# A change to a kernel

A Trainium2 kernel in raw Bass. Each change is traced through the code before it is run; then its result is given, and at the end why.

## The inputs

From the reference program:

~~~python
kernel_name = 'mk_gps_d2_gnn_r8_9a125d'
~~~

The reference program's inputs, by name, type and shape:

~~~text
x: float32 [384, 1024]
src: int32 [6144]
dst: int32 [6144]
edge_type_5: int32 [6144]
L0_gnn_edge_type_weights: float32 [4]
L0_gnn_wq: float32 [1024, 1024]
L0_gnn_bq: float32 [1024]
L0_gnn_wk: float32 [1024, 1024]
L0_gnn_bk: float32 [1024]
L0_gnn_wv: float32 [1024, 1024]
L0_gnn_bv: float32 [1024]
L0_gnn_wiq: float32 [1024, 1024]
L0_gnn_biq: float32 [1024]
L0_gnn_wik: float32 [1024, 1024]
L0_gnn_bik: float32 [1024]
L0_gnn_wiv: float32 [1024, 1024]
L0_gnn_biv: float32 [1024]
L0_gnn_wo: float32 [1024, 1024]
L0_gnn_bo: float32 [1024]
L0_mix_Wq: float32 [1024, 512]
L0_mix_Wk: float32 [1024, 512]
L0_mix_Wv: float32 [1024, 512]
L0_mix_Wo: float32 [512, 1024]
L0_mix_bo: float32 [1024]
L0_ffn_w1: float32 [512, 1024]
L0_ffn_b1: float32 [512]
L0_ffn_w2: float32 [1024, 512]
L0_ffn_b2: float32 [1024]
L1_gnn_W1: float32 [1024, 512]
L1_gnn_b1: float32 [512]
L1_gnn_Wg: float32 [4, 1024, 1]
L1_gnn_bg: float32 [4, 1]
L1_mix_Wq: float32 [1024, 1024]
L1_mix_bq: float32 [1024]
L1_mix_Wk: float32 [1024, 1024]
L1_mix_bk: float32 [1024]
L1_mix_Wv: float32 [1024, 1024]
L1_mix_bv: float32 [1024]
L1_mix_Wp: float32 [1024, 1024]
L1_mix_bp: float32 [1024]
L1_ffn_gate_W: float32 [1024, 8]
L1_ffn_W1: float32 [8, 1024, 256]
L1_ffn_b1: float32 [8, 256]
L1_ffn_W2: float32 [8, 256, 1024]
L1_ffn_b2: float32 [8, 1024]
~~~

## The kernel

This version passes the check below. Parts that the changes do not touch are left out, as marked.

~~~python
import concourse.bass as bass
from concourse import mybir
import math
from contextlib import ExitStack
F32 = mybir.dt.float32
F32R = mybir.dt.float32r
BF16 = mybir.dt.bfloat16
F16 = mybir.dt.float16
I32 = mybir.dt.int32
U32 = mybir.dt.uint32
ALU = mybir.AluOpType
ACT = mybir.ActivationFunctionType
X = mybir.AxisListType.X
P = 128
N = 384
NT = N // P
D = 1024
KD = D // P
# ... lines 19 to 21 left out
E = 6144
EC = E // P
NTYPE = 4
HOPS = 4
EXPERTS, EHID = 8, 256
HALF = 512
EPS = 1e-5
# ... lines 29 to 37 stand in the diff
ROWS = {}
_at = 0
for _n, _l in (("biv", D), ("bo", D), ("mix_bo", D), ("ffn_b1", HID), ("ffn_b2", D), ("gnn_b1", HID),
# ... lines 41 to 50 left out
COLS = {"v1": 0, "q1": 8, "k1": 16, "q2": 24, "k2": 32, "e1": 40}
def schedule():
    steps, units = [], []
    def unit(name, i):
        steps.append(("unit", len(units), name, i))
        units.append((name, i))
    def run(name, a, b):
# ... lines 58 to 81 stand in the diff
    run("q1", 0, 2)
    steps.append(("mix0_kT", (0, 1)))
    run("q1", 2, 3)
    steps.append(("mix0_kT", (2,)))
    run("q1", 3, 4)
    steps.append(("mix0_context",))
    run("q1", 4, 6)
    steps.append(("mix0_qT", (0, 1)))
    run("q1", 6, 7)
    steps.append(("mix0_qT", (2, 3)))
    run("q1", 7, 8)
# ... lines 93 to 99 stand in the diff
    steps.append(("scores", 0))
    steps.append(("scores", 1))
    steps.append(("exps", 0))
# ... lines 103 to 155 left out
    after = {1: [("hop_dot", 0)], 3: [("hop_row", 0), ("hop_mul", 0)], 4: [("hop_msg", 0), *exps("q", 0, 0)],
             5: [*exps("q", 0, 1), *ends("q", 0, 0)], 6: [("hop_sum", 0), *exps("q", 0, 2), *ends("q", 0, 1), ("hop_dot", 1)],
             7: ends("q", 0, 2), 8: [("hop_row", 1), *exps("k", 0, 0), ("hop_mul", 1)],
             9: [("hop_msg", 1), *exps("k", 0, 1), *ends("k", 0, 0)],
             10: [("queries", 0), *exps("k", 0, 2), *ends("k", 0, 1)],
             11: [("hop_sum", 1), ("queries", 1), *ends("k", 0, 2)], 12: [("hop_dot", 2)],
# ... lines 162 to 211 left out
    steps = list(steps)
# ... lines 213 to 232 left out
def plan_banks():
    uses, fulls, where = [0] * 8, [0] * 8, {}
    def product(name, bank, unit=None):
        uses[bank] += 1
        if unit is None:
            fulls[bank] += 1
            where[name] = (bank, uses[bank], None, fulls[bank])
        else:
            where[name] = (bank, uses[bank], "unit", unit + 1)
    single = group = 0
    for s in STEPS:
        kind = s[0]
        if kind == "unit":
# ... lines 246 to 252 stand in the diff
                    product(f"{name}.{i}", i % 6 if name == "e1" else single % 6, u)
                    single += 1
            else:
                per = NODE_MAJOR[name][1]
                if i % per == 0:
                    for t in range(NT):
                        b = {("wo", 0): (0, 6, 1), ("e2", 0): (4, 5, 0), ("e2", 8): (1, 2, 3)}.get((name, i), tuple(range(
# ... lines 260 to 276 stand in the diff
            for k in range(2 * s[1], 2 * s[1] + 2):
                product(f"y.{k}", 6 + k % 2)
        elif kind == "degree":
            product("degree", 7)
        elif kind == "norm":
            product("norm", 7)
        elif kind == "mix0_kT":
            for t in s[1]:
                product(f"kn.{t}", 6 + t % 2)
        elif kind == "mix0_context":
            product("mix_context", 7)
        elif kind == "mix0_qT":
            for j in s[1]:
                product(f"qT.{j}", 6 + j % 2)
# ... lines 291 to 342 left out
def gps_kernel(nc, weights, x_in, edges, rows, cols, tiny, w1_in, w2_in, gate_in, eb2_in, out):
    with ExitStack() as ctx:
        def sem(name):
            return ctx.enter_context(nc.semaphore(name))
        base = (nc.sbuf_base + 63) // 64 * 64
        fence = ctx.enter_context(nc.sbuf_tensor("fence", [P, (nc.sbuf_usable_end - nc.sbuf_base) // 4 - 16], F32))
        del fence
        def at(name, shape, dt, kib):
            return nc.alloc_sbuf_tensor_at(name, shape, dt, offset=base + int(kib * 1024))
        XA, R0, R1, R2, R3, AT, MASK, CNT, RAWS, HIS, LOS, ROWS_AT, SMALL = (
# ... lines 353 to 358 left out
        mask = at("mask", [P, NT, N], F32, MASK)
        count = at("count", [P, NT, N], F32, CNT)
        def pair(name, chunks, width, kib):
            return at(name, [P, 2, chunks, width], F32R, kib)
        TT = {"xn1": pair("xn1T", KD, N, R0), "v1": pair("v1T", KD, N, R1), "q1": pair("q1T", KD, N, R1),
              "k1": pair("k1T", KD, N, R3), "o": pair("oT", KD, N, R0), "mixo": pair("mixoT", KH, N, XA),
# ... lines 365 to 391 stand in the diff
        kcat = at("kcat", [P, 2, 2, N], F32R, AT + 6)
        prob = at("prob", [P, 2, NT, N], F32, AT + 12)
# ... lines 394 to 399 left out
        mkn = at("mkn", [P, 2, NT, HID], F32R, R3)
        mvn = at("mvn", [P, 2, NT, HID], F32R, R3 + 12)
        base1 = at("base1", [P, NT, D], F32, R1)
        base2 = at("base2", [P, NT, D], F32, R1 + 12)
        w1r = at("w1r", [P, KD * HID], F32, R2)
# ... lines 405 to 449 left out
        ones = at("ones", [P, P], F32, SMALL + 0.75)
# ... lines 451 to 453 left out
        w8 = at("w8", [P, 3, 4], F32, SMALL + 1.625)
        stats = at("stats", [P, NT, 2, 6], F32, SMALL + 1.6875)
        mv = at("mv", [P, NT, 2], F32, SMALL + 1.875)
# ... lines 457 to 461 left out
        shift = at("shift", [P, 2, NT], F32, SMALL + 3.5)
        dis = at("dis", [P, 2, NT], F32, SMALL + 2.0625)
        top1 = at("top1", [P, 2, NT], F32, SMALL + 2.125)
        rsum = at("rsum", [P, 2, NT], F32, SMALL + 2.1875)
        nmax = at("nmax", [P, 2, NT], F32, SMALL + 2.25)
        mk_s = at("mk_s", [P, 3, KH], F32, SMALL + 2.3125)
        h8 = at("h8", [P, NT, 8], F32, SMALL + 2.375)
        q_s = at("q_s", [P, 8, NT], F32, SMALL + 2.5)
        w_s = at("w_s", [P, 2, 2], F32, SMALL + 2.625)
        aij = at("aij", [P, 2, NT], F32, SMALL + 2.6875)
        den = at("den", [P, 6], F32, SMALL + 2.75)
        k8 = at("k8", [P, NT, 8], F32, SMALL + 2.8125)
        span = at("span", [P, 2, 2, NT], F32, SMALL + 2.9375)
# ... lines 475 to 482 stand in the diff
        raw_landed = [sem(f"raw_landed{r}") for r in range(RAW)]
        hi_split = sem("hi_split")
        unit_split = sem("unit_split")
        unit_done = sem("unit_done")
        act_hi = sem("act_hi")
        row_landed = [sem(f"row_landed{r}") for r in range(ROW_SLOTS)]
        x_landed = sem("x_landed")
        bo_added, b2_landed, x1_added, bp_added = (sem(n) for n in ("bo_added", "b2_landed", "x1_added", "bp_added"))
        x_tile = [sem(f"x_tile{t}") for t in range(NT)]
# ... lines 492 to 503 stand in the diff
        v_ones = sem("v_ones")
        node_split = sem("node_split")
# ... lines 506 to 534 left out
        def out_of(name):
            return bank[WHERE[name][0]]
        def wait_bank(pe, name):
            b, n, _, _ = WHERE[name]
            if n > 1:
                pe.wait_ge(bank_emptied[b], n - 1)
        def wait_full(eng, name):
            b, _, by, n = WHERE[name]
            eng.wait_ge(unit_done if by else bank_full[b], n)
        def full(ins, name):
            ins.then_inc(bank_full[WHERE[name][0]], 1)
        def wait_emptied(eng, name):
            b, n, _, _ = WHERE[name]
            eng.wait_ge(bank_emptied[b], n)
        def emptied(ins, name):
            ins.then_inc(bank_emptied[WHERE[name][0]], 1)
# ... lines 551 to 574 left out
        def _(sp):
            sp.dma_start(edge_i[:], edges).then_inc(edges_landed, 16)
# ... lines 577 to 587 left out
            for s in STEPS:
                if s[0] == "unit":
# ... lines 590 to 602 left out
                    if (name, i) == ("g1", 1):
                        load_row("wg0", lambda: wait_emptied(sp, "v2.1.2"))
# ... lines 605 to 638 left out
        def _(pool):
            pn = [0]
            def link(ins):
                pn[0] += 1
                ins.then_inc(p_chain, 1)
                pool.wait_ge(p_chain, pn[0])
            link(pool.memset(minus_round[:], -ROUND))
            pool.memset(minus_half[:], -0.5).then_inc(consts, 1)
            link(pool.memset(ident[:], 0.0))
            link(pool.affine_select(out=ident[:], in_=ident[:], compare_op=ALU.not_equal, fill=1.0, base=0,
                                    pattern=[[-1, P]], channel_multiplier=1))
# ... lines 650 to 664 stand in the diff
            def norm_power():
                for t in range(NT):
                    pool.wait_ge(ln_stats, NT * lns[0] + t + 1)
                    ins = pool.tensor_tensor(rstd[:, t:t + 1], var[:, t:t + 1], minus_half[:, 0:1], ALU.pow)
                    if lns[0] in (0, 2) and t < NT - 1:
                        link(ins)
                        ins = pool.tensor_scalar(shift[:, 1, t:t + 1], mv[:, t, 0:1], rstd[:, t:t + 1], -1.0, ALU.mult, ALU.mult)
                    ins.then_inc(ln_rstd, 1)
                lns[0] += 1
# ... lines 674 to 701 stand in the diff
                if s[0] == "in_stats":
                    t = s[1]
                    pool.wait_ge(in_var, t + 1)
                    link(pool.tensor_scalar(power_in[:, t:t + 1], mv[:, t, 1:2], 1.0 + EPS, EPS * EPS, ALU.mult, ALU.add))
# ... lines 706 to 712 left out
                if s[0] == "x_out":
# ... lines 714 to 716 left out
                    pool.tensor_scalar(shift[:, 1, t:t + 1], mv[:, t, 0:1], rstd[:, t:t + 1], -1.0, ALU.mult,
# ... lines 718 to 724 left out
                        own, other = slice(64 * r, 64 * r + 64), slice(64 - 64 * r, 128 - 64 * r)
                        pool.dma_start(f(kcat[other, r]), f(kcat[own, r])).then_inc(k_twice, 16)
# ... lines 727 to 736 stand in the diff
                        add_row("bo", t, base1).then_inc(bo_added, 16)
                    pool.wait_ge(bo_added, 16 * NT)
# ... lines 739 to 760 left out
                if s[0] == "gate":
# ... lines 762 to 764 left out
                    pool.tensor_copy(expert[:], expert_i[:]).then_inc(consts, 1)
# ... lines 766 to 768 left out
        def _(act):
# ... lines 770 to 797 left out
            def soft_exp(name, c, t):
# ... lines 799 to 804 left out
                for j in range(nh):
                    hs = slice(j * DH, (j + 1) * DH)
                    act.activation(dst[:, hs], src[:, hs], ACT.Exp, bias=h8[:, t, j:j + 1],
                                   accum_out=k8[:, t, j:j + 1]).then_inc(q_exp, 1)
            for t in range(NT - 1):
                act.wait_ge(ln_rstd, t + 1)
                act.activation(xn1[:, t], x_sb[:, t], ACT.Identity, bias=shift[:, 1, t:t + 1],
                               scale=rstd[:, t:t + 1]).then_inc(xn1_ready, 1)
            split_up_to(0)
            for s in EVAC_STEPS:
                kind = s[0]
# ... lines 816 to 822 stand in the diff
                    if s[1] == "xn4":
                        for t in range(NT - 1):
# ... lines 825 to 829 left out
                    for k in range(KD):
                        chunk_hi(s[1], k, f"{s[1]}.{k}")
                    if s[1] == "xn1":
# ... lines 833 to 838 left out
                if kind == "unit":
# ... lines 840 to 842 left out
                    if name in ("v1", "q1", "k1"):
                        if (name, i) == ("q1", 0):
                            wait_unit(act, "v2", 7)
# ... lines 846 to 857 left out
                    if name == "mk":
                        act.wait_ge(mk_max, i + 1)
                        emptied(act.activation(ekT[:, i], out_of(f"mk.{i}")[:, 0:N], ACT.Exp, bias=mk_s[:, 0, i:i + 1],
                                               accum_out=mk_s[:, 1, i:i + 1]), f"mk.{i}")
                    if name in NODE_MAJOR and i % NODE_MAJOR[name][1] == NODE_MAJOR[name][1] - 1:
                        c = i // NODE_MAJOR[name][1]
                        for t in range(NT):
                            pr = f"{name}.{c}.{t}"
                            sl = slice(c * HALF, (c + 1) * HALF)
                            if name == "v2":
                                wait_emptied(act, pr)
                                hi_part(v2[:, 0, t, sl], v2f[:, t, sl])
                            if name == "v":
# ... lines 871 to 877 stand in the diff
                if kind in ("ahead", "ahead_hi"):
                    split_up_to(split[0])
# ... lines 880 to 907 left out
                if kind == "exps":
                    h = s[1]
                    act.wait_ge(s_max, h + 1)
                    for t in range(NT):
                        act.activation(prob[:, h % 2, t], prob[:, h % 2, t], ACT.Exp, scale=0.125,
                                       bias=nmax[:, h % 2, t:t + 1], accum_out=rsum[:, h % 2, t:t + 1]).then_inc(s_exp, 1)
# ... lines 914 to 921 left out
                if kind == "attend":
                    h = s[1]
                    hs = slice(64 * (h % 2), 64 * (h % 2) + 64)
                    if h == 0:
                        wait_unit(act, "k1", 7)
                    hi_part(TT["o"][hs, 0, h // 2], out_of(f"attend.{h}")[hs, 0:N], f"attend.{h}")
                if kind == "ffn_abs":
# ... lines 929 to 931 left out
                    act.activation(dst[:].rearrange("p a b -> p (a b)"), src[:], ACT.Abs,
                                   accum_out=w_s[:, 0, w:w + 1]).then_inc(w_abs, 1)
                if kind == "w_cast":
# ... lines 935 to 937 left out
                    act.wait_ge(consts, 7)
                    act.activation(dst[:].rearrange("p a b -> p (a b)"), src[:], ACT.Identity,
                                   bias=minus_round[:]).then_inc(w_quant, 1)
                if kind == "gelu_table":
                    act.wait_ge(consts, 7)
# ... lines 943 to 958 left out
                if kind == "square":
# ... lines 960 to 963 left out
                    act.activation(junk[:, 0:HID], hn[:, t], ACT.Square, accum_out=h_s[:, 0, t:t + 1]).then_inc(sq_ready, 1)
# ... lines 965 to 988 left out
                if kind == "hop_row":
# ... lines 990 to 992 left out
                    for t in range(NT):
                        ins = act.activation(msg[:, t], out_of(f"ai.{n}")[:, 0:N], ACT.Tanh, bias=aij[:, 1, t:t + 1])
# ... lines 995 to 1030 left out
        def _(dve):
            vn, hi, split, late = [0], [0], [0], []
            def link(ins):
                vn[0] += 1
                ins.then_inc(v_chain, 1)
                dve.wait_ge(v_chain, vn[0])
            def note(ins):
                vn[0] += 1
                ins.then_inc(v_chain, 1)
            def noted():
                dve.wait_ge(v_chain, vn[0])
            def lo_part(dst, src, hi_ap, name=None, col=None):
                hi[0] += 1
                dve.wait_ge(act_hi, hi[0])
                if col is None:
                    ins = dve.tensor_tensor(dst, src, f(hi_ap), ALU.subtract)
                else:
                    ins = dve.scalar_tensor_tensor(dst, src, bias[:, col:col + 1], f(hi_ap), ALU.add, ALU.subtract)
# ... lines 1049 to 1051 left out
            def split_unit(u):
                dve.wait_ge(hi_split, u + 1)
                dve.tensor_tensor(w_lo[:, u % RING], raw[:, u % RAW], f(w_hi[:, u % RING]),
                                  ALU.subtract).then_inc(unit_split, 1)
# ... lines 1056 to 1065 left out
            def tile_stats(t):
# ... lines 1067 to 1069 left out
                dve.tensor_scalar(var[:, t:t + 1], mv[:, t, 1:2], EPS, None, ALU.add).then_inc(ln_stats, 1)
# ... lines 1071 to 1092 left out
            def soft_end(name, c, t):
# ... lines 1094 to 1097 left out
                ins = dve.reciprocal(k8[:, t], k8[:, t])
# ... lines 1099 to 1112 left out
            def wo_out(c, t):
                pr = f"wo.{c}.{t}"
                sl = slice(c * HALF, (c + 1) * HALF)
                dve.wait_ge(base1_ready, 16 * NT)
                wait_full(dve, pr)
                emptied(dve.tensor_tensor_reduce(out=base1[:, t, sl], in0=out_of(pr)[:], in1=base1[:, t, sl],
                                                 scale=1.0, scalar=-3.0e38, op0=ALU.add, op1=ALU.max,
                                                 accum_out=span[:, 0, c, t:t + 1]), pr)
# ... lines 1121 to 1124 left out
            def expert_split(i):
                e = i // 2
                tile = TT["h_a"] if i < KD else TT["h_b"]
# ... lines 1128 to 1134 left out
                dve.tensor_tensor(tile[:, 1, i % KD], hf[:, i % 2], f(tile[:, 0, i % KD]), ALU.subtract).then_inc(h_scaled, 1)
            def dead_edges(q, first=0, end=4):
                pr = f"keys.{q}"
# ... lines 1138 to 1173 stand in the diff
                for c in range(2):
# ... lines 1175 to 1185 stand in the diff
                    if s[1] == 0:
# ... lines 1187 to 1197 stand in the diff
                        link(dve.tensor_tensor(w8[:, 2], w8[:, 2], w8[:, 0], ALU.add))
                        dve.tensor_scalar(w8[:, 2], w8[:, 2], 8.0, None, ALU.mult).then_inc(w8_ready, 1)
                        dve.wait_ge(w8_ready, 1)
                        link(dve.tensor_scalar(value[:], cls[:], 0.0, w8[:, 2, 0:1], ALU.is_equal, ALU.mult))
                        for k in range(1, NTYPE):
                            link(dve.tensor_scalar(chosen[:], cls[:], float(k), w8[:, 2, k:k + 1], ALU.is_equal, ALU.mult))
                            ins = dve.tensor_tensor(value[:], value[:], chosen[:], ALU.add)
                            if k == NTYPE - 1:
                                ins.then_inc(valued, 1)
                            else:
                                link(ins)
                if kind == "transpose":
                    for k in range(KD):
                        chunk_lo(s[1], k, f"{s[1]}.{k}")
                        if s[1] == "xn1" and k == 0:
                            split_up_to(0)
                    split_up_to(AHEAD - 1 if s[1] == "xn1" else late.pop())
# ... lines 1215 to 1232 stand in the diff
                if kind == "norm":
                    wait_full(dve, "norm")
                    for t in range(NT):
                        ins = dve.scalar_tensor_tensor(count[:, t], count[:, t], dis[:, 1, t:t + 1], out_of("norm")[:, 0:N],
                                                       ALU.mult, ALU.mult)
                        if t == NT - 1:
                            emptied(ins, "norm")
                if kind == "unit":
# ... lines 1241 to 1248 left out
                    if name in ("q2", "k2"):
                        for r in range(2):
# ... lines 1251 to 1253 left out
                            src, high, low = ((qcat[own, i % 2, r], qcat[other, i % 2, r]) if name == "q2" else
                                              (kcat[own, r, 0], kcat[own, r, 1])), None, None
                            high, low = src
                            ins = dve.scalar_tensor_tensor(low, out_of(f"{name}.{i}")[own, 0:N],
# ... lines 1258 to 1261 left out
                            elif name == "k2":
                                ins.then_inc(k_half, 1)
                    if (name, i) == ("q", 0):
                        wait_emptied(dve, f"ffn_o.{NT - 1}.1")
                        dve.memset(f(ctx1[:]), 0.0).then_inc(ctx_f, 1)
                        dve.tensor_copy(v_hi[:, :, :, P:P + 2].rearrange("p t j c -> p (t j) c"),
                                        ones[:, 0:2 * NT * KH].rearrange("p (j c) -> p j c", c=2)).then_inc(v_ones, 1)
                    if name == "mk":
                        wait_full(dve, f"mk.{i}")
                        dve.tensor_reduce(mk_s[:, 0, i:i + 1], out_of(f"mk.{i}")[:, 0:N], X, ALU.max,
                                          negate=True).then_inc(mk_max, 1)
                    if name in NODE_MAJOR and i % NODE_MAJOR[name][1] == NODE_MAJOR[name][1] - 1:
                        c = i // NODE_MAJOR[name][1]
                        sl = slice(c * HALF, (c + 1) * HALF)
                        if name in ("v2", "v"):
# ... lines 1277 to 1281 left out
                                emptied(dve.tensor_tensor(v2f[:, t, sl] if name == "v2" else vf[:, t], out_of(pr)[:],
                                                          row(rw, c * HALF, (c + 1) * HALF), ALU.add), pr)
                            for t in range(NT):
                                wait_emptied(dve, f"{name}.{c}.{t}")
                                if name == "v2":
                                    low, high, src = v2[:, 1, t, sl], v2[:, 0, t, sl], v2f[:, t, sl]
                                else:
                                    low, high, src = v_lo[:, t], v_hi[:, t, :, 0:P], vf[:, t].rearrange("p (j c) -> p j c", c=P)
                                lo_part(low, src, high).then_inc(node_split, 1)
# ... lines 1291 to 1323 left out
                if kind == "mix0_context":
                    wait_emptied(dve, "mk.3")
# ... lines 1326 to 1349 left out
                if kind == "scores":
                    h = s[1]
                    b = h % 2
                    if h == 0:
                        dve.wait_ge(mask_ready, 16)
# ... lines 1355 to 1386 left out
                if kind == "ffn_mean":
# ... lines 1388 to 1395 left out
                    dve.tensor_scalar(raw_w[:], raw_w[:], -1.0, ROUND, ALU.max, ALU.add).then_inc(w_unit, 1)
                if kind == "in_stats":
# ... lines 1398 to 1400 left out
                    dve.bn_aggr(mv[:, t], stats[:, t]).then_inc(in_var, 1)
# ... lines 1402 to 1415 left out
                if kind == "in_round":
                    t = s[1]
                    dve.wait_ge(in_nat, t + 1)
                    dve.tensor_scalar(xq[:, t], xn2[:, t], ROUND, ROUND, ALU.add, ALU.subtract).then_inc(in_quant, 1)
# ... lines 1420 to 1437 left out
                if kind == "h_round":
                    t = s[1]
                    dve.wait_ge(sq_ready, t + 1)
                    dve.tensor_scalar(hn[:, t], hn[:, t], h_s[:, 5, t:t + 1], ROUND, ALU.mult, ALU.add).then_inc(h_rounded, 1)
# ... lines 1442 to 1470 left out
                if kind == "hop_dot":
# ... lines 1472 to 1475 left out
                    for t in range(NT):
                        for j in range(2):
                            dve.wait_ge(v_chain, vn[0] - (t + j > 0))
                            note(dve.tensor_tensor_reduce(out=gjunk[:, j], in0=g[:, t], in1=row(f"wg{n}", j * HID, (j + 1) * HID),
                                                          scale=1.0, scalar=0.0, op0=ALU.mult, op1=ALU.add,
                                                          accum_out=aij[:, j, t:t + 1]))
                    noted()
                    dve.tensor_scalar(aij[:, 1], aij[:, 1], tiny_sb[:, 4 + n:5 + n], None, ALU.add).then_inc(aij_ready, 1)
                if kind == "hop_mul":
                    wait_emptied(dve, f"ai.{s[1]}")
                    dve.tensor_tensor(msg[:], msg[:], count[:], ALU.mult).then_inc(msg_f, 1)
# ... lines 1487 to 1502 left out
                if kind == "context":
                    dve.wait_ge(ctx_f, 1)
                    for b in range(2):
# ... lines 1506 to 1510 left out
                        for r in range(2):
                            hs = slice(64 * r, 64 * r + 64)
                            note(dve.tensor_tensor(ctx1[hs, 1, js, hs], src[hs, :, hs], f(ctx1[hs, 0, js, hs]), ALU.subtract))
                            ins = dve.tensor_tensor(ctx1[hs, 1, js, P + r], src[hs, :, P], f(ctx1[hs, 0, js, P + r]),
# ... lines 1515 to 1539 left out
                if kind == "gate_weights":
                    dve.wait_ge(gate_hi, 1)
                    dve.tensor_tensor(gate2[:, :, EXPERTS:2 * EXPERTS], gate[:].rearrange("p (k e) -> p k e", e=EXPERTS),
                                      f(gate2[:, :, 0:EXPERTS]), ALU.subtract).then_inc(gate_ready, 1)
# ... lines 1544 to 1548 left out
                if kind == "gate_pick":
                    link(dve.memset(cw[:], 0.0))
                    dve.wait_ge(consts, 8)
# ... lines 1552 to 1573 left out
                if kind == "gate_rows":
                    low = slice(64, 96)
# ... lines 1576 to 1579 left out
                if kind == "eb2":
                    dve.wait_ge(eb2_hi, 1)
                    low = slice(32, 64)
                    dve.tensor_tensor(eb2_parts[low], eb2[low], f(eb2_parts[low]), ALU.subtract).then_inc(eb2_ready, 1)
        @block.tensor
        def _(pe):
# ... lines 1586 to 1596 left out
            def transposes(name, srcs):
# ... lines 1598 to 1600 left out
                full(last, name)
            def spread(name, col):
                wait_bank(pe, name)
                for t in range(NT):
# ... lines 1605 to 1611 stand in the diff
                pr = f"keys.{q}"
                wait_bank(pe, pr)
                for j in range(4):
                    c = 4 * q + j
                    for h in range(2):
                        last = pe.matmul(out_of(pr)[:, j * P:(j + 1) * P], key_part[:, h, c:c + 1].to_broadcast([P, P]),
                                         ident_h[:], start=(h == 0), stop=(h == 1))
# ... lines 1619 to 1648 stand in the diff
                        elif k == 0:
                            pe.wait_ge(nat_ready, n + t + 1)
# ... lines 1651 to 1654 left out
                        if t == NT - 1:
                            full(last, pr)
                if kind == "transpose_y":
                    pe.wait_ge(y_ready, (NT + 1) * (s[1] // 2 + 1))
# ... lines 1659 to 1665 stand in the diff
                            last = pe.matmul(out_of("degree")[:, 2 * c:2 * c + 2], count[:, r, c * P:(c + 1) * P], ones[:, 0:2],
                                             start=(r == 0), stop=(r == NT - 1))
                    full(last, "degree")
                if kind == "norm":
                    pe.wait_ge(dis_ready, 1)
                    spread("norm", lambda t: dis[:, 1, t:t + 1])
# ... lines 1672 to 1770 left out
                if kind == "mix0_kT":
                    wait_emptied(pe, "mk.3")
                    for t in s[1]:
                        transposes(f"kn.{t}", [ekT[:, j, t * P:(t + 1) * P] for j in range(KH)])
                if kind == "mix0_context":
# ... lines 1776 to 1778 left out
                    wait_emptied(pe, "mv.0.2")
# ... lines 1780 to 2034 left out
~~~

## The check

Each version is built for the chip and then run in the instruction-level simulator with its race detector on. The run must end, and the outputs must be finite and agree with the reference within bounds. A version can fail by a data race, a semaphore race, a deadlock, NaN or inf, wrong values, a read of memory that it has not written, or a refusal by the build. The simulator fills memory that was never written with NaN and refuses most reads of bytes that still belong to an earlier tile.

## Change 1, to the kernel above

~~~diff
--- before.py
+++ after.py
@@ -29,9 +29,8 @@
 CLIP = 1e-5
 ROUND = 12582912.0
 NO_EDGE = -1.0e30
-FOLD, DIGIT = N // 2, 4096.0
+LATER = 4096.0
 GROUPS = EC // 4
-EARLY = 4
 LATE, BEHIND = 5, 9
 RAW, RING, AHEAD = 3, 4, 3
 TILED = RING
@@ -58,24 +57,13 @@
         for i in range(a, b):
             unit(name, i)
     steps.append(("transpose", "xn1"))
-    for i in range(GROUPS):
-        run("v1", i, i + 1) if i < KD else run("mk", i - KD, i - KD + 1)
-        if i:
-            steps.append(("graph", i - 1))
-        if i < GROUPS - 1:
-            steps.append(("edges", i))
-        if i == GROUPS - 2:
-            steps.append(("edges", GROUPS - 1))
-    steps.append(("graph", GROUPS - 1))
-    steps.append(("counts",))
-    run("v2", 0, 4)
-    for k in range(NTYPE):
-        run("v2", 4 + k, 5 + k)
-    run("mv", 0, 1)
-    steps.append(("degree",))
-    run("mv", 1, 3)
-    steps.append(("norm",))
-    run("mv", 3, 4)
+    q = 0
+    for n in range(KD + 4 + 8):
+        run("v1", n, n + 1) if n < KD else run("mk", n - KD, n - KD + 1) if n < KD + 4 else run("v2", n - KD - 4, n - KD - 3)
+        if q < GROUPS and n == 3 * q // 2:
+            steps.append(("edges", q))
+            q += 1
+    run("mv", 0, 4)
     run("mq", 0, 4)
     steps.extend([("soft_exp", "mq", 0, 0), ("ahead",), ("soft_exp", "mq", 0, 1), ("soft_end", "mq", 0, 0),
                   ("soft_exp", "mq", 0, 2), ("soft_end", "mq", 0, 1), ("soft_end", "mq", 0, 2)])
@@ -93,7 +81,11 @@
     steps.append(("mix0_out", (0, 1)))
     run("k1", 0, 1)
     steps.append(("mix0_out", (2, 3)))
-    run("k1", 1, 8)
+    run("k1", 1, 6)
+    steps.append(("degree",))
+    run("k1", 6, 7)
+    steps.append(("norm",))
+    run("k1", 7, 8)
     unit("k2", 0)
     unit("q2", 0)
     steps.append(("first_k", "q2", 1))
@@ -246,7 +238,7 @@
             _, u, name, i = s
             if name in FEATURE_MAJOR:
                 if name in ("v1", "mk"):
-                    product(f"{name}.{i}", (0, 6, 1, 2)[i % 4], u)
+                    product(f"{name}.{i}", i % 3, u)
                 elif name in ("q2", "k2"):
                     product(f"{name}.{i}", {("k2", 0): 1, ("k2", 1): 1, ("q2", 0): 4, ("q2", 2): 1}.get((name, i), 0), u)
                 else:
@@ -260,17 +252,10 @@
                             3 * (group % 2), 3 * (group % 2) + 3)))[t]
                         product(f"{name}.{i // per}.{t}", b, UNIT_OF[(name, i + per - 1)] if t == NT - 1 else None)
                     group += 1
-        elif kind == "graph":
-            if s[1] + 1 < GROUPS - 1:
-                product(f"keys.{s[1] + 1}", 7)
-            if s[1] == GROUPS - 3:
-                product(f"keys.{GROUPS - 1}", 7)
-            if s[1] == GROUPS - 1:
-                for t in range(NT):
-                    product(f"count.{t}", 3 + t)
+        elif kind == "edges":
+            for q in (0, 1) if s[1] == 0 else (s[1] + 1,) if s[1] + 1 < GROUPS else ():
+                product(f"keys.{q}", 7 - q % 2)
         elif kind == "transpose":
-            if s[1] == "xn1":
-                product("keys.0", 7)
             for k in range(KD):
                 product(f"{s[1]}.{k}", (0, 6, 1, 2, 3, 4, 5, 7)[k] if s[1] == "xn1" else k)
         elif kind == "transpose_y":
@@ -365,27 +350,19 @@
               "xn3": pair("xn3T", KD, N, R0), "q1T": pair("qT_l1", KH, N, R3 + 12), "y": at("yT", [P, KD, 2, N], F32R, R1).rearrange("p k a n -> p a k n"),
               "xn4": pair("xn4T", KD, N, R0), "h_a": pair("hT_a", KD, N, R1), "h_b": pair("hT_b", KD, N, R3)}
         xn1 = at("xn1_nat", [P, NT, D], F32, R2 + 10)
-        onehot = at("onehot", [P, 8, 3, N], BF16, R3 + 2)
         edge_i = at("edge_i", [P, 3, EC], I32, R2)
         edge_f = at("edge_f", [P, 3, EC], F32, R2 + 1)
-        key = at("key", [P, EC], F32, R2 + 2)
+        key = at("key", [P, EC], F32, R3)
         four0 = at("four0", [P, EC], F32, R2 + 2.25)
         cls = at("cls", [P, EC], F32, R2 + 2.5)
-        dead = at("dead", [P, EC], F32, R2 + 3)
-        flat = at("flat", [P, EC], F32, R2 + 2.75)
-        spare = at("spare", [P, EC], F32, R2 + 3.25)
-        beyond = at("beyond", [P, 1], F32, R2 + 3.5)
-        beyond_i = at("beyond_i", [P, 1], I32, R2 + 3.53125)
+        flat = at("flat", [P, EC], F32, R3 + 0.25)
+        spare = at("spare", [P, EC], F32, R3 + 0.5)
+        beyond = at("beyond", [P, 4], F32, R3 + 0.75)
+        beyond_i = at("beyond_i", [P, 4], I32, R3 + 0.78125)
+        same = at("same", [P, 2, 4 * P], F32, R3 + 2)
+        later = at("later", [P, 7 * P], F32, R3 + 6)
         chosen = at("chosen", [P, EC], F32, R2 + 8)
-        upper = at("upper", [P, EC], F32, R2 + 3.75)
-        folded = at("folded", [P, EC], F32, R2 + 9.625)
-        digit = at("digit", [P, EC], F32, R2 + 9.8125)
-        packed = at("packed", [P, 2, N], F32, R3 + 20.5)
-        same = at("same", [P, 2, P], F32, R2 + 4)
-        later = at("later", [P, P], F32, R2 + 5)
-        node_i = at("node_i", [P, N], I32, R2 + 5.5)
-        node = at("node", [P, N], F16, R2 + 7)
-        key_part = at("key_part", [P, 2, EC], F16, R2 + 9.25)
+        key_part = at("key_part", [P, 2, EC], F16, R3 + 1)
         v2f = at("v2f", [P, NT, D], F32, AT + 18)
         v2 = at("v2", [P, 2, NT, D], F32R, R2)
         qcat = at("qcat", [P, 2, 2, N], F32R, AT)
@@ -475,8 +452,12 @@
         power_in = at("power_in", [P, NT], F32, SMALL + 3)
         place = at("place", [P, EC + NT], I32, SMALL + 3.75)
         value = at("value", [P, EC], F32, SMALL + 4)
-        table = nc.dram_tensor("edge_table", (N * N + P, 1), F32, kind="Internal").ap()
-        table_tiles = table[0:N * N].rearrange("(t p m) o -> p t (m o)", p=P, m=N)
+        total = at("total", [P, EC], F32, SMALL + 4.25)
+        def table(name):
+            return nc.dram_tensor(name, (N * N + 4 * P, 1), F32, kind="Internal").ap()
+        def tiles_of(tab):
+            return tab[0:N * N].rearrange("(t p m) o -> p t (m o)", p=P, m=N)
+        mask_table, count_table = table("mask_table"), table("count_table")
         bank = [ctx.enter_context(nc.psum_tensor(f"bank{b}", [P, 512], F32)) for b in range(8)]
         bank_full = [sem(f"bank_full{b}") for b in range(8)]
         bank_emptied = [sem(f"bank_emptied{b}") for b in range(8)]
@@ -492,12 +473,11 @@
         small_landed = sem("small_landed")
         edges_landed = sem("edges_landed")
         consts = sem("consts")
-        onehots = sem("onehots")
-        onehots_used = sem("onehots_used")
         key_ready = sem("key_ready")
         w8_exp, w8_ln, w8_neg, w8_one, w8_ready = (sem(n) for n in ("w8_exp", "w8_ln", "w8_neg", "w8_one", "w8_ready"))
         mask_ready = sem("mask_ready")
-        table_clear, placed, valued, scattered = (sem(n) for n in ("table_clear", "placed", "valued", "scattered"))
+        mask_clear, count_clear, placed, valued = (sem(n) for n in ("mask_clear", "count_clear", "placed", "valued"))
+        scattered, summed = sem("scattered"), sem("summed")
         ln_stats, ln_rstd, nat_ready = sem("ln_stats"), sem("ln_rstd"), sem("nat_ready")
         xn1_ready, xn4_ready = sem("xn1_ready"), sem("xn4_ready")
         counted, dis_ready = sem("counted"), sem("dis_ready")
@@ -650,15 +630,6 @@
             pool.tensor_copy(ident_b[:], ident[:]).then_inc(consts, 1)
             link(pool.memset(ones[:], 1.0))
             pool.tensor_copy(ident_h[:], ident[:]).then_inc(consts, 1)
-            pool.affine_select(out=later[:], in_=ones[:], compare_op=ALU.is_gt, fill=0.0, base=0,
-                               pattern=[[1, P]], channel_multiplier=-1).then_inc(consts, 1)
-            link(pool.iota(node_i[:], pattern=[[1, N]], base=0, channel_multiplier=0))
-            pool.tensor_copy(node[:], node_i[:]).then_inc(consts, 1)
-            link(pool.iota(beyond_i[:], pattern=[[1, 1]], base=N * N, channel_multiplier=1))
-            pool.tensor_copy(beyond[:], beyond_i[:]).then_inc(consts, 1)
-            for t in range(NT):
-                ins = pool.iota(place[:, EC + t:EC + t + 1], pattern=[[1, 1]], base=t * P * (N + 1), channel_multiplier=N + 1)
-            ins.then_inc(consts, 1)
             def power(dst, src, scale, n):
                 link(pool.tensor_scalar(dst, src, scale, EPS, ALU.mult, ALU.add))
                 return pool.tensor_tensor(dst, dst, minus_half[:, 0:n], ALU.pow)
@@ -674,28 +645,46 @@
             def add_row(name, t, dst):
                 o, n = ROWS[name]
                 return pool.dma_start(dst[:, t], rows[o:o + n].partition_broadcast(P), accum_op=ALU.add)
-            def scatter(n, src):
-                pool.indirect_dma_start(table[:, :], bass.IndirectOffsetOnAxis(ap=place[:, n:n + 1].bitcast(U32), axis=0),
-                                        src, None).then_inc(scattered, 16)
-            def scatter_group(q):
-                pool.wait_ge(placed, q + 1)
-                for c in range(4 * q, 4 * q + 4):
-                    pool.wait_ge(scattered, 16 * (NT + c))
-                    scatter(c, value[:, c:c + 1])
+            def scatter(tab, n, src, **how):
+                return pool.indirect_dma_start(tab[:, :], bass.IndirectOffsetOnAxis(ap=place[:, n:n + 1].bitcast(U32), axis=0),
+                                               src, None, **how)
             lns = [0]
             norm_power()
             link(pool.memset(mask[:], 8 * NO_EDGE))
-            pool.dma_start(table_tiles, mask[:]).then_inc(table_clear, 16)
+            pool.dma_start(tiles_of(mask_table), mask[:]).then_inc(mask_clear, 16)
+            link(pool.memset(later[:], LATER))
+            pool.affine_select(out=later[:], in_=later[:], compare_op=ALU.is_gt, fill=1.0, base=-3 * P,
+                               pattern=[[1, 7 * P]], channel_multiplier=-1).then_inc(consts, 1)
+            link(pool.iota(beyond_i[:], pattern=[[P, 4]], base=N * N, channel_multiplier=1))
+            pool.tensor_copy(beyond[:], beyond_i[:]).then_inc(consts, 1)
+            for t in range(NT):
+                ins = pool.iota(place[:, EC + t:EC + t + 1], pattern=[[1, 1]], base=t * P * (N + 1), channel_multiplier=N + 1)
+                if t:
+                    ins.then_inc(consts, 1)
+            link(pool.memset(count[:], 0.0))
+            pool.dma_start(tiles_of(count_table), count[:]).then_inc(count_clear, 16)
             for s in STEPS:
                 if s == ("edges", 0):
-                    pool.wait_ge(table_clear, 16)
+                    pool.wait_ge(mask_clear, 16)
                     pool.wait_ge(w8_ready, 1)
                     pool.wait_ge(consts, 7)
                     for t in range(NT):
-                        scatter(EC + t, w8[:, 2, NTYPE - 1:NTYPE])
+                        scatter(mask_table, EC + t, w8[:, 2, NTYPE - 1:NTYPE]).then_inc(scattered, 16)
+                    pool.wait_ge(count_clear, 16)
                     pool.wait_ge(valued, 1)
-                if s[0] == "edges" and s[1] < EARLY:
-                    scatter_group(s[1])
+                    for q in range(GROUPS):
+                        pool.wait_ge(placed, q + 1)
+                        pool.wait_ge(scattered, 16 * (NT + 4 * q))
+                        for c in range(4 * q, 4 * q + 4):
+                            scatter(mask_table, c, value[:, c:c + 1]).then_inc(scattered, 16)
+                        if q:
+                            pool.wait_ge(summed, 16 * 4 * q)
+                        for c in range(4 * q, 4 * q + 4):
+                            scatter(count_table, c, total[:, c:c + 1], compute_op=ALU.add).then_inc(summed, 16)
+                    pool.wait_ge(scattered, 16 * (NT + EC))
+                    pool.dma_start(mask[:], tiles_of(mask_table)).then_inc(mask_ready, 16)
+                    pool.wait_ge(summed, 16 * EC)
+                    pool.dma_start(count[:], tiles_of(count_table)).then_inc(counted, 16)
                 if s[:2] == ("transpose", "xn4"):
                     lns[0] += 1
                     norm_power()
@@ -727,10 +716,6 @@
                 if s[0] == "degree":
                     wait_emptied(pool, "degree")
                     pool.tensor_tensor(dis[:, 1], dis[:, 0], minus_half[:, 0:NT], ALU.pow).then_inc(dis_ready, 1)
-                    for q in range(EARLY, GROUPS):
-                        scatter_group(q)
-                    pool.wait_ge(scattered, 16 * (NT + EC))
-                    pool.dma_start(mask[:], table_tiles).then_inc(mask_ready, 16)
                 if s[0] == "attend" and s[1] == H0 - 1:
                     pool.wait_ge(x_landed, 16)
                     for t in range(NT):
@@ -816,7 +801,7 @@
                 if s == ("edges", 0):
                     act.wait_ge(w8_neg, 1)
                     act.activation(w8[:, 1], w8[:, 0], ACT.Exp).then_inc(w8_exp, 1)
-                if s == ("graph", 0):
+                if s == ("edges", 1):
                     act.wait_ge(w8_one, 1)
                     act.activation(w8[:, 2], w8[:, 1], ACT.Ln).then_inc(w8_ln, 1)
                 if kind == "transpose":
@@ -871,7 +856,7 @@
                                 wait_emptied(act, pr)
                                 hi_part(v_hi[:, t, :, 0:P], vf[:, t].rearrange("p (j c) -> p j c", c=P))
                             if name == "mv":
-                                act.wait_ge(counted, NT)
+                                act.wait_ge(placed, GROUPS)
                                 hi_part(mvn[:, 0, t], out_of(pr)[:], pr)
                     if name == "e1" and i >= BEHIND:
                         expert(i)
@@ -1138,36 +1123,27 @@
                 wait_full(dve, pr)
                 for j in range(first, end):
                     c = 4 * q + j
-                    ins = dve.scalar_tensor_tensor(same[:, c % 2], out_of(pr)[:, j * P:(j + 1) * P], key[:, c:c + 1],
-                                                   later[:], ALU.is_equal, ALU.mult, accum_out=dead[:, c:c + 1])
+                    ins = dve.scalar_tensor_tensor(same[:, c % 2], out_of(pr)[:], key[:, c:c + 1],
+                                                   later[:, (3 - j) * P:(7 - j) * P], ALU.is_equal, ALU.mult,
+                                                   accum_out=total[:, c:c + 1])
                     if j == 3:
                         emptied(ins, pr)
                         wait_emptied(dve, pr)
                     else:
                         link(ins)
             def edge_group(q):
-                if q:
-                    dead_edges(q)
+                dead_edges(q)
                 noted()
                 sl = slice(4 * q, 4 * q + 4)
-                link(dve.tensor_scalar(spare[:, sl], dead[:, sl], 0.0, beyond[:], ALU.is_gt, ALU.mult))
+                link(dve.scalar_tensor_tensor(spare[:, sl], total[:, sl], LATER, beyond[:], ALU.is_ge, ALU.mult))
                 dve.tensor_tensor(place[:, sl], spare[:, sl], flat[:, sl], ALU.max).then_inc(placed, 1)
-                for j in range(4):
-                    c = 4 * q + j
-                    if c >= 8:
-                        dve.wait_ge(onehots_used, c - 7)
-                    dve.tensor_scalar(onehot[:, c % 8, 0], node[:], edge_f[:, 0, c:c + 1], None, ALU.is_equal)
-                    dve.tensor_scalar(onehot[:, c % 8, 1, 0:FOLD], node[:, 0:FOLD], folded[:, c:c + 1], digit[:, c:c + 1],
-                                      ALU.is_equal, ALU.mult).then_inc(onehots, 1)
             dve.wait_ge(edges_landed, 16)
             link(dve.tensor_copy(edge_f[:], edge_i[:]))
             link(dve.scalar_tensor_tensor(key[:], edge_f[:, 1], 1.0 / 512, edge_f[:, 0], ALU.mult, ALU.add))
             dve.tensor_copy(key_part[:, 0], edge_f[:, 0])
             dve.tensor_scalar(key_part[:, 1], edge_f[:, 1], 1.0 / 512, None, ALU.mult).then_inc(key_ready, 1)
-            note(dve.tensor_scalar(upper[:], edge_f[:, 1], float(FOLD), None, ALU.is_ge))
             link(dve.tensor_scalar(four0[:], edge_f[:, 2], 0.0, 4.0, ALU.is_equal, ALU.mult))
-            note(dve.scalar_tensor_tensor(folded[:], upper[:], -float(FOLD), edge_f[:, 1], ALU.mult, ALU.add))
-            note(dve.tensor_scalar(digit[:], upper[:], DIGIT - 1.0, 1.0, ALU.mult, ALU.add))
+            note(dve.scalar_tensor_tensor(flat[:], edge_f[:, 0], float(N), edge_f[:, 1], ALU.mult, ALU.add))
             note(dve.scalar_tensor_tensor(cls[:], edge_f[:, 2], -1.0, four0[:], ALU.add, ALU.add))
             for t in range(NT):
                 dve.wait_ge(x_tile[t], 16)
@@ -1175,11 +1151,7 @@
                     half_stats(x_sb, t, c)
                 tile_stats(t)
             dve.wait_ge(key_ready, 1)
-            dve.wait_ge(consts, 7)
-            dead_edges(0, 0, 1)
-            note(dve.scalar_tensor_tensor(flat[:], edge_f[:, 0], float(N), edge_f[:, 1], ALU.mult, ALU.add))
             layer_norm(x_sb, xn1, NT - 1)
-            dead_edges(0, 1, 4)
             for s in EVAC_STEPS:
                 kind = s[0]
                 if kind == "edges":
@@ -1187,11 +1159,11 @@
                         dve.wait_ge(small_landed, 32)
                         link(dve.tensor_scalar(w8[:, 2], tiny_sb[:, 0:4], -1.0, None, ALU.mult))
                         dve.tensor_tensor(w8[:, 0], tiny_sb[:, 0:4], w8[:, 2], ALU.min).then_inc(w8_neg, 1)
-                    edge_group(s[1])
-                if kind == "graph":
-                    if s[1] == 0:
+                        dve.wait_ge(consts, 7)
+                    if s[1] == 1:
                         dve.wait_ge(w8_exp, 1)
                         dve.tensor_scalar(w8[:, 1], w8[:, 1], 1.0, None, ALU.add).then_inc(w8_one, 1)
+                    edge_group(s[1])
                     if s[1] == 1:
                         dve.wait_ge(w8_ln, 1)
                         link(dve.tensor_scalar(w8[:, 0], tiny_sb[:, 0:4], 0.0, None, ALU.max))
@@ -1215,18 +1187,6 @@
                 if kind == "transpose_y":
                     for k in range(2 * s[1], 2 * s[1] + 2):
                         chunk_lo("y", k, f"y.{k}")
-                if kind == "counts":
-                    for t in range(NT):
-                        pr = f"count.{t}"
-                        wait_full(dve, pr)
-                        src, high, low = out_of(pr)[:, 0:N], packed[:, 0], packed[:, 1]
-                        link(dve.tensor_scalar(high, src, 1.0 / DIGIT, -0.375, ALU.mult, ALU.add))
-                        link(dve.tensor_scalar(high, high, ROUND, ROUND, ALU.add, ALU.subtract))
-                        note(dve.tensor_tensor(count[:, t, FOLD:N], high[:, 0:FOLD], high[:, FOLD:N], ALU.add))
-                        emptied(dve.scalar_tensor_tensor(low, high, -DIGIT, src, ALU.mult, ALU.add), pr)
-                        wait_emptied(dve, pr)
-                        dve.tensor_tensor(count[:, t, 0:FOLD], low[:, 0:FOLD], low[:, FOLD:N], ALU.add).then_inc(counted, 1)
-                        dve.wait_ge(counted, t + 1)
                 if kind == "degree":
                     wait_full(dve, "degree")
                     emptied(dve.tensor_scalar(dis[:, 0], out_of("degree")[:, 0:2 * NT:2], 1.0, None, ALU.max), "degree")
@@ -1605,7 +1565,7 @@
                     last = pe.matmul(out_of(name)[:, t * P:(t + 1) * P], col(t).to_broadcast([P, P]), ident[:],
                                      start=True, stop=True)
                 full(last, name)
-            pe.wait_ge(consts, 4)
+            pe.wait_ge(consts, 3)
             pe.wait_ge(key_ready, 1)
             nats = {"xn1": (xn1, 0), "xn4": (xn4, 2 * NT)}
             def keys(q):
@@ -1619,30 +1579,11 @@
                 full(last, pr)
             for s in STEPS:
                 kind = s[0]
-                if kind == "graph":
-                    if s[1] == 0:
-                        pe.wait_ge(consts, 7)
-                        for t in range(NT):
-                            wait_bank(pe, f"count.{t}")
-                    if s[1] + 1 < GROUPS - 1:
-                        keys(s[1] + 1)
-                    for c in range(4 * s[1], 4 * s[1] + 4):
-                        pe.wait_ge(onehots, c + 1)
-                        for t in range(NT):
-                            src = onehot[:, c % 8, 0, t * P:(t + 1) * P]
-                            half = 2 * c // EC * FOLD
-                            b = pe.matmul(bank[3 + t][:, half:half + FOLD], src, onehot[:, c % 8, 1, 0:FOLD],
-                                          start=(c % (EC // 2) == 0), stop=(c % (EC // 2) == EC // 2 - 1))
-                            if c == EC - 1:
-                                full(b, f"count.{t}")
-                        if c < EC - 1:
-                            b.then_inc(onehots_used, 1)
-                    if s[1] == GROUPS - 3:
-                        keys(GROUPS - 1)
+                if kind == "edges":
+                    for q in (0, 1) if s[1] == 0 else (s[1] + 1,) if s[1] + 1 < GROUPS else ():
+                        keys(q)
                 if kind == "transpose":
                     src, n = nats[s[1]]
-                    if s[1] == "xn1":
-                        keys(0)
                     for t, k in [(t, k) for t in range(NT) for k in range(KD - 1)] + [(t, KD - 1) for t in range(NT)]:
                         if k == 0 and t < NT - 1:
                             pe.wait_ge(xn1_ready if s[1] == "xn1" else xn4_ready, t + 1)
@@ -1659,7 +1600,7 @@
                     for k in range(2 * s[1], 2 * s[1] + 2):
                         transposes(f"y.{k}", [qf[:, t, k * P:(k + 1) * P] for t in range(NT)])
                 if kind == "degree":
-                    pe.wait_ge(counted, NT)
+                    pe.wait_ge(counted, 16)
                     wait_bank(pe, "degree")
                     for c in range(NT):
                         for r in range(NT):
~~~

### Trace

1. The hunks in order.
- Constants: `FOLD`, `DIGIT`, `EARLY` go; `LATER = 4096.0` comes.
- `schedule`: graph and counts steps go; twelve `edges` steps are spread over v1, mk, v2; degree and norm move into k1.
- `plan_banks`: v1/mk use `i % 3`; `keys.q` uses bank `7 - q % 2`.
- SBUF: `key`, `flat`, `spare`, `beyond`, `same`, `later`, `key_part` move to R3; one-hot buffers go; `total` is added at SMALL+4.25; two DRAM tables replace one.
- Semaphores: `mask_clear`, `count_clear`, `summed` added; one-hot ones removed.
- Pool: constants renumbered; all scatters in `("edges", 0)`, plus accumulating scatters.
- ACT: Ln at edges 1; the mv wait is now `placed`.
- DVE: 512-wide duplicate test; counts removed.
- PE: keys at edges; degree waits `counted` 16.

2. Schedule by hand. `n == 3 * q // 2` gives q=0 at n=0, 1 at 1, 2 at 3, 6 at 9, 8 at 12, 10 at 15 and 11 at 16. The loop runs to n=19, so all twelve groups are emitted. n=12..19 is v2.0..7, so groups 10 and 11 follow unit v2.3, whose evacuation writes `v2` at R2.

3. Does v2 overwrite live edge data? `v2` takes 24 KiB of R2, over `edge_f`, `cls`, `four0`, `chosen`. `edge_group` now reads only `total`, `beyond`, `spare`, `flat`, `key`, `later`, at R3 or SMALL. `edge_f` is last read in the DVE preamble, and `cls` and `chosen` in edges 1. ACT writes v2 after `wait_emptied(act, pr)`, an increment DVE makes after those reads. That closes it.

4. R3 layout in bytes: `key` 0-192, `flat` 256-448, `spare` 512-704, `beyond` 768-784, `beyond_i` 800-816, `key_part` 1024-1216, `same` 2048-6144, `later` 6144-9728. No two overlap. `mkn` starts at R3 and is written at mix0_kT. ACT has by then passed `act.wait_ge(placed, GROUPS)` at mv, which follows DVE's last use; PE's last `key_part` read precedes the bank DVE consumed. The R3 occupants in left-out lines cannot be checked, nor can other tenants around SMALL+4.25; `value` ends at 4.1875, below `total`.

5. `consts`: minus_half 1, ident_b 2, ident_h 3, later 4, beyond 5, place t=1 6, t=2 7, expert 8. Does the lack of a t=0 increment matter? Each Q7 core runs its share in order, so the completion of t=1 on all cores covers t=0. The waits for 7 and 8 keep their meaning. PE's `consts` 3 covers `ident_h`, which keys needs; the finished `later` is read only by DVE, after `dve.wait_ge(consts, 7)` in edges 0. Pool can reach 7: it needs only `ln_stats` and its own links.

6. Duplicate logic. `affine_select` keeps 4096 where y - p - 384 > 0, otherwise 1. The slice `(3 - j) * P` makes this x > 128j + p. So a later equal edge in the 512 adds 4096 and an earlier or own one adds 1. The last copy holds its multiplicity, at most 512; the others are at least 4096. `is_ge` times `beyond` sends those to N*N + 128j + p, at most 147967, inside N*N+512. `place` takes the max with flat. The sum meaning of `accum_out` fits the old test `dead > 0`. Apart from the [P,1] `key` scalar and `accum_out`, each operand shape is [P,4] or [P,512], with one PSUM input.

7. Keys banks: at edges 0 PE writes keys.0 (bank 7, after xn1.7) and keys.1 (bank 6, after xn1.1). At edges 1 it writes keys.2 in bank 7 once DVE empties keys.0 in its own edges 0. At edges 10 it writes keys.11 in bank 6 after keys.9; edges 11 writes none. Plan order equals PE order. v1/mk use 0, 1, 2; mk.3 is bank 0, and v2.0 there waits for it through `wait_bank`. No cycle appears.

8. w8 chain: ACT edges 0 gives `w8_exp`; DVE edges 1 waits for it and gives `w8_one` before `edge_group(1)`; ACT edges 1 gives `w8_ln`; DVE then gives `w8_ready` and `valued`. Pool stands in edges 0 throughout. Does anyone need Pool before `placed` 12? The printed DVE, ACT and PE lines from edges 0 to edges 11 wait on no later Pool increment. No deadlock is seen there.

9. Scatter counts. Three self scatters give 48. q=0 waits 48, q=1 waits 112, q=11 waits 752, the end 816. Each value equals everything issued so far, so partial engine counts cannot satisfy it early. `summed` likewise: q=1 waits 64, q=11 waits 704, the end 768.

10. Are the four accumulating DMAs in flight unsafe? The Trainium skill, DMA page, says duplicate indices in an accumulate lose additions and nothing holds bytes between concurrent accumulates. Step 6 leaves one live copy per 512 edges, and dead ones get distinct cells by j and p. Groups are separated by the `summed` wait. Mask writes retain last-edge-wins for the same reason. The live addresses do not collide.

11. Does an accumulate read unwritten DRAM? `count_table` is cleared over `tab[0:N * N]` only, while dead edges add into the 512 cells beyond. About 0.9 duplicate pairs per group are expected if the edges are uniform, so this probably happens. The cell's old value is NaN in the simulator, and the result stays NaN. Is it consumed? `dma_start(count[:], tiles_of(count_table))` reads only `tab[0:N*N]`, so it reaches no count or output. Whether the simulator objects to the inline read is the open risk. `compute_op` as a builder argument is also untested by earlier lines.

12. Count and mask order. The memset of `count` is linked, then copied to the table; `count_clear` 16 precedes the accumulates and the copy back. PE degree waits `counted` 16, with rows from `edge_f` 0 and columns from `edge_f` 1 as before. DVE norm rewrites `count` after PE's norm, which follows PE's degree reads and `dis_ready`. The scores wait for `mask_ready` remains.

13. Degree in k1: PE issues degree, k1.6, then norm, which waits `dis_ready`. DVE empties degree, and Pool raises it to the power. DVE needs only earlier PE products if the evacuation order keeps degree ahead of k1.7; the lines making `EVAC_STEPS` are left out.

14. Weighing: ordering, counts, banks and duplicate arithmetic close. The riskiest new access is the accumulate into uncleared padding; it is confined because the copy back stops at N*N. An objection by the simulator there would be a NaN or an unwritten read, possible but not shown. The forecast is a pass with moderate confidence.

Verdict before the run: it passes the check (chance of passing: 60 in 100).

### Result

The version passed the check. It also gave the right result on a Trainium2 chip.

## Why change 1 passed

A near version failed with a data race:

~~~text
RaceCondition: Single-core race (core 0)
WRITE(v2_83) without proper synchronization with prior op READ(key_part_81) which is PE instruction #473, but this WRITE is only synchronized with PE instructions through #472.
Prior Instruction I-4931 :  PE Matmult wait:S[bank_emptied6]>=6 out=[dt.float32@bank6_set:[[512, 128], [1, 128]]] in=[dt.float16@ident_h_144_set:[[128, 128], [1, 128]], dt.float16@key_part_81_set+44:[[96, 128], [0, 128]]] start_tensor_calc=True stop_tensor_calc=False tile_size=(128, 128) tile_position=(0, 0) 
[cut]
~~~

From that version to this one:

~~~diff
--- before.py
+++ after.py
@@ -363,5 +363,5 @@
         later = at("later", [P, 7 * P], F32, R3 + 6)
         chosen = at("chosen", [P, EC], F32, R2 + 8)
-        key_part = at("key_part", [P, 2, EC], F16, R2 + 9.25)
+        key_part = at("key_part", [P, 2, EC], F16, R3 + 1)
         v2f = at("v2f", [P, NT, D], F32, AT + 18)
         v2 = at("v2", [P, 2, NT, D], F32R, R2)
~~~

The change spreads the duplicate tests over v1, mk and v2, so `keys.11` is now issued in edges 10, after unit v2.3. That moves a PE read of `key_part` past the last matmul that the chunk-0 write of `v2` depends on.

`v2` fills 24 KiB from R2, and a `key_part` at `R2 + 9.25` lies inside it. The write into `v2` follows `wait_emptied(act, pr)` for v2.0, which is ordered after the matmuls of v2.0 to v2.3 but not after `keys.11`.

The near version's message fits this. The prior read is `key_part_81_set+44`, column 44 = 4·11 + 0, into bank 6, with `bank_emptied6>=6` (xn1.1 and keys.1, 3, 5, 7, 9). The write to `v2` is ordered only through PE #472, and the read is #473. The writer is likely ACT's `hi_part` into `v2`; the message is cut before naming it.

The line `key_part = at("key_part", [P, 2, EC], F16, R3 + 1)` takes the operand out of `v2`. At R3, `act.wait_ge(placed, GROUPS)` comes before ACT's mv evacuation: the twelfth `placed` follows DVE's `wait_full` on keys.11, hence PE's last read.

In the kernel before the change, R2 was safe because `keys(GROUPS - 1)` was issued at graph 9, before `run("v2", 0, 4)`. The rule comes from the message: a write must be ordered after the last read of the same bytes.

The trace in hindsight. The forecast was right. Step 4 decided it: `key_part` at bytes 1024 to 1216 of R3, and the `placed` wait that follows PE's last read of it. Step 2 had already placed group 10 after v2.3, where the near version broke.



The recounts agree: 48, 112, 752 and 816 for `scattered`; 64, 704 and 768 for `summed`; 147967 as the last padding index; about 0.9 pairs per group if edges are uniform.

The pass settles, for this check, step 11's doubts about adding into uncleared padding and about `compute_op`. Step 4's `mkn` write at mix0_kT and its R3 neighbours, and step 13's `EVAC_STEPS`, rested on left-out lines. Step 11's edge distribution was an assumption.

To carry over. When a schedule change moves a reader later, list every buffer that it still reads and check that the next tenant of those bytes waits on something that follows the new last read, on the reader's own engine too.
